# A change to a kernel

A Trainium2 kernel in raw Bass. Each change is traced through the code before it is run; then its result is given, and at the end why.

## The inputs

From the reference program:

~~~python
kernel_name = 'mk_gps_d2_gnn_r32_91c959'
~~~

The reference program's inputs, by name, type and shape:

~~~text
x: float32 [625, 256]
src: int32 [20625]
dst: int32 [20625]
edge_type_8: int32 [20625]
edge_weight1: float32 [20625, 1]
L0_gnn_basis: float32 [4, 256, 256]
L0_gnn_comp: float32 [8, 4]
L0_gnn_loop_weight: float32 [256, 256]
L0_gnn_bias_param: float32 [256]
L0_mix_Wq: float32 [256, 256]
L0_mix_bq: float32 [256]
L0_mix_Wk: float32 [256, 256]
L0_mix_bk: float32 [256]
L0_mix_Wv: float32 [256, 256]
L0_mix_bv: float32 [256]
L0_mix_Wo: float32 [256, 256]
L0_mix_bo: float32 [256]
L0_mix_W1: float32 [256, 1024]
L0_mix_b1: float32 [1024]
L0_mix_W2: float32 [1024, 256]
L0_mix_b2: float32 [256]
L0_mix_ln1_g: float32 [256]
L0_mix_ln1_b: float32 [256]
L0_mix_ln2_g: float32 [256]
L0_mix_ln2_b: float32 [256]
L0_ffn_Wr: float32 [256, 8]
L0_ffn_br: float32 [8]
L0_ffn_ln_g: float32 [8, 256]
L0_ffn_ln_b: float32 [8, 256]
L0_ffn_W1: float32 [8, 256, 1024]
L0_ffn_b1: float32 [8, 1024]
L0_ffn_W2: float32 [8, 1024, 256]
L0_ffn_b2: float32 [8, 256]
L1_gnn_W_bases: float32 [256, 128]
L1_gnn_W_comb: float32 [256, 96]
L1_gnn_b_comb: float32 [96]
L1_gnn_conv_bias: float32 [256]
L1_gnn_gn_weight: float32 [256]
L1_gnn_gn_bias: float32 [256]
L1_gnn_gn_mean_scale: float32 [256]
L1_mix_W_qk: float32 [2, 256, 256]
L1_mix_b_qk: float32 [2, 256]
L1_mix_W_v: float32 [256, 256]
L1_mix_b_v: float32 [256]
L1_mix_gamma: float32 [256]
L1_mix_beta: float32 [256]
L1_ffn_Wr: float32 [256, 64]
L1_ffn_br: float32 [64]
L1_ffn_W1: float32 [64, 256, 512]
L1_ffn_b1: float32 [64, 512]
L1_ffn_W2: float32 [64, 512, 256]
L1_ffn_b2: float32 [64, 256]
~~~

## The kernel

This version passes the check below. Parts that the changes do not touch are left out, as marked.

~~~python
from contextlib import ExitStack
import concourse.bass as bass
from concourse import mybir
F32 = mybir.dt.float32
BF16 = mybir.dt.bfloat16
I32 = mybir.dt.int32
U32 = mybir.dt.uint32
ALU = mybir.AluOpType
ACT = mybir.ActivationFunctionType
AX = mybir.AxisListType
N = 625
TP = 125
NT = N // TP
D = 256
KD = D // 128
NP = N + 1
HN = NP // 2
E = 20625
EP = 125
EC = E // EP
# ... lines 21 to 25 left out
DB = 128
NH, NK, FH = 8, 12, 32
# ... lines 28 to 30 left out
GRING = 15
EG = EC // GRING
WIN = 128
# ... lines 34 to 37 left out
EPS = 1e-5
VECS = [("bq", 2), ("b1", 8), ("bqk", 4), ("gamma", 2), ("beta", 2), ("eg", 16), ("eb", 16), ("eb1", 64)]
VCOL, _n = {}, 0
for _name, _k in VECS:
    VCOL[_name] = _n
    _n += _k
NVEC = _n
ROWS = ["bk", "bv", "bo", "b2", "ln1_g", "ln1_b", "ln2_g", "ln2_b", "gbias", "cbias", "gnw", "gnb", "gnms", "lbv"]
class Chain:
    def __init__(self, eng, sem):
        self.eng, self.sem, self.n, self.off = eng, sem, 0, None
    def mark(self, ins):
        self.n += 1
        ins.then_inc(self.sem, 1)
    def wait(self):
        self.eng.wait_ge(self.sem, self.n if self.off is None else self.off + self.n)
    def done(self, ins):
        self.mark(ins)
        self.wait()
# ... lines 57 to 61 left out
def gps_kernel(nc, a):
    with ExitStack() as ctx:
        def sb(name, shape, dt=F32):
            return ctx.enter_context(nc.sbuf_tensor(name, shape, dt))
        def sem(name):
            return ctx.enter_context(nc.semaphore(name))
        ps = ctx.enter_context(nc.psum_tensor("ps", [128, 8, 512], F32))
        iota_f = sb("iota_f", [128, N])
        ident = sb("ident", [128, 128])
# ... lines 71 to 81 left out
        apart = sb("apart", [EP, EC])
        unsorted = sb("unsorted", [EP, 1])
        loose = sb("loose", [1, 1], I32)
# ... lines 85 to 90 left out
        vecs = sb("vecs", [128, NVEC])
# ... lines 92 to 114 left out
        lwq, lwk, lwv = wq, wkv[:, :, 0:D], wkv[:, :, D:2 * D]
        x = sb("x", [TP, NT, D])
        xn = sb("xn", [TP, NT, D])
        xnT = sb("xnT", [128, KD, NP])
        xT2 = sb("xT2", [128, KD, NP])
        ya = sb("ya", [TP, NT, D])
# ... lines 121 to 125 left out
        ohf = sb("ohf", [EP, 3, N])
        stage = sb("stage", [TP, 2 * R0 * D])
# ... lines 128 to 130 left out
        big = sb("big", [128, 8, NP])
        qphi = sb("qphi", [128, KD, NP])
        kphi = sb("kphi", [TP, NT, D])
# ... lines 134 to 138 left out
        scr = sb("scr", [128, NP])
# ... lines 140 to 149 left out
        bas = yb
        basT = combT
        wgt = sb("wgt", [TP, NT, NH * NK])
        agg = big[0:TP, :, :].rearrange("p a b -> p (a b)")[:, 0:NT * 3 * DB].rearrange("p (t n) -> p t n", t=NT)
# ... lines 154 to 157 left out
        held = sb("held", [128, 1])
        gmean = tmpf[:, 0:D]
        kmax = sb("kmax", [128, KD])
        ksum = sb("ksum", [128, KD])
        lam = tmpf[:, 0:KD * D].rearrange("p (c d) -> p c d", c=KD)
# ... lines 163 to 173 left out
        flat = big[:, :, :].rearrange("p a b -> p (a b)")
# ... lines 175 to 188 left out
        run = stage[:, 0:2 * GRING * DB].rearrange("p (s d) -> p s d", d=DB)
# ... lines 190 to 197 left out
        total = flat[0:TP, 3770:3770 + E0]
        ended = flat[0:1, 3780:3780 + NBLK * E0].rearrange("p (b e) -> p b e", e=E0)
        blkf = flat[0:1, 3920:3920 + NBLK]
# ... lines 201 to 203 left out
        zerof = flat[:, 0:SPARE // 512 * D]
        xe = flat[0:CAP, 0:1024].rearrange("p (s d) -> p s d", s=4)
        ye = flat[0:CAP, 1024:2048].rearrange("p (s d) -> p s d", s=4)
        hs = flat[0:CAP, 2048:3072].rearrange("p (s d) -> p s d", s=2)
        hact = flat[:, 3072:3072 + 8 * CAP].rearrange("p (s c n) -> p s c n", s=2, c=4)
# ... lines 209 to 218 stand in the diff
        fys = nc.dram_tensor("fys", [NBLK * 128, D], F32, kind="Internal")
        ys = nc.dram_tensor("ys", [SPARE, D], F32, kind="Internal")
        msgs = nc.dram_tensor("msgs", [N * R0, D], F32, kind="Internal")
        ld_edges = sem("ld_edges")
        ld_x = sem("ld_x")
        ld_vec = sem("ld_vec")
        ld_w, ld_lw = sem("ld_w"), sem("ld_lw")
        consts_ready = sem("consts_ready")
        dchain, achain, pchain = sem("dve_step"), sem("act_step"), sem("pool_step")
        edges_ready, ed_mm, ed_low, ed_out = sem("edges_ready"), sem("ed_mm"), sem("ed_low"), sem("ed_out")
        e_oh, e_used, sums_out = sem("e_oh"), sem("e_used"), sem("sums_out")
# ... lines 230 to 236 stand in the diff
        var_ready, rstd_ready = sem("var_ready"), sem("rstd_ready")
        norm_ready = sem("norm_ready")
        tr_mm, tr_copied = sem("tr_mm"), sem("tr_copied")
        wrel_ready = sem("wrel_ready")
        h_mm, h_copied, h_stored = sem("h_mm"), sem("h_copied"), sem("h_stored")
        gathered = [sem(f"gathered{i}") for i in range(GRING)]
# ... lines 243 to 247 left out
        run_step, mx_agg = sem("run_step"), sem("mx_agg")
        r_mm, r_out, r_pre, r_exp = sem("r_mm"), sem("r_out"), sem("r_pre"), sem("r_exp")
        c_mm, c_out = sem("c_mm"), sem("c_out")
        mx_mm, mx_out, mx_kept = sem("mx_mm"), sem("mx_out"), sem("mx_kept")
        l_mm, l_out, l_pre, l_exp = sem("l_mm"), sem("l_out"), sem("l_pre"), sem("l_exp")
# ... lines 253 to 271 left out
        def row(name, parts=TP):
            return rows[0:parts, ROWS.index(name), :]
# ... lines 274 to 288 left out
        def passes(sp, i, first, w1v, w2v, c1, c2, f):
            for u in range(2):
                e = u if i is None else i * 2 + u
                if i is not None or first:
                    sp.wait_ge(moe_used, first + u - 1 if i is None else i * 2 + (first + u - 1))
                sp.dma_start(wa[:, u, 0:c1 * f].rearrange("p (c h) -> p c h", c=c1),
                             w1v[bass.ds(e, 1)].rearrange("o p c h -> p (o c) h")).then_inc(moe_w[u], 16)
                sp.dma_start(wb[:, u, 0:c2 * D].rearrange("p (c h) -> p c h", c=c2),
                             w2v[bass.ds(e, 1)].rearrange("o p c h -> p (o c) h")).then_inc(moe_w[u], 16)
# ... lines 298 to 318 left out
        def _(sp):
            for w, name in enumerate(("src", "dst", "edge_type_8")):
                by_chunk = a[name].rearrange("(c e) -> c e", e=EP)
                sp.dma_start(raw[:, w, 0, :], by_chunk[0:128]).then_inc(ld_edges, 16)
                sp.dma_start(raw[0:ROWCH[1], w, 1, :], by_chunk[128:EC]).then_inc(ld_edges, 16)
# ... lines 324 to 330 left out
            for name, src in (("bq", a["L0_mix_bq"]), ("b1", a["L0_mix_b1"]),
# ... lines 332 to 337 left out
                sp.dma_start(vecrows[VCOL[name]:VCOL[name] + v.shape[0], :], v).then_inc(ld_vec, 16)
# ... lines 339 to 373 left out
            for dst, src in ((lwq, a["L1_mix_W_qk"][0]), (lwk, a["L1_mix_W_qk"][1]), (lwv, a["L1_mix_W_v"])):
                sp.dma_start(dst[:, :, :], chunked(src)).then_inc(ld_lw, 16)
# ... lines 376 to 379 left out
            def block_weights(s, c):
# ... lines 381 to 387 left out
                sp.dma_start(fw2[:, c % 2], f2v[bass.ds(e, 1)].rearrange("o p c h -> p (o c) h")
# ... lines 389 to 392 left out
            def expert_weights(e, slot):
                sp.dma_start(ew1[:, slot], w1v[bass.ds(e, 1)].rearrange("o p c h -> p (o c) h")
                             ).then_inc(ew_loaded[slot], 16)
                sp.dma_start(ew2[:, slot], w2v[bass.ds(e, 1)].rearrange("o p c h -> p (o c) h")
                             ).then_inc(ew_loaded[slot], 16)
# ... lines 398 to 403 stand in the diff
                    expert_weights(i * 4 + q, q)
            sp.wait_ge(sparse_done, 1)
            crowded = sp.value_load(overi[0:1, 0:1], min_val=0, max_val=1)
            with sp.If(crowded > 0):
                dense_weights(sp, 0, a["L1_ffn_W1"], a["L1_ffn_W2"], E1)
            with sp.Else():
                sp.nop()
# ... lines 411 to 414 left out
        def _(pool):
            step = Chain(pool, pchain)
# ... lines 417 to 421 left out
            pool.tensor_copy(identb[:, :], ident[:, :]).then_inc(consts_ready, 1)
# ... lines 423 to 433 left out
            for c in range(EC):
                if c >= GRING:
                    pool.wait_ge(e_used, c - GRING + 4)
                pool.indirect_dma_start(gath[:, c % GRING, :], None, msgs.ap(),
                                        bass.IndirectOffsetOnAxis(ap=rowid[:, c:c + 1].bitcast(U32), axis=0)
                                        ).then_inc(gathered[c % GRING], 16)
# ... lines 440 to 456 left out
            pool.wait_ge(p_out, 2)
            pool.wait_ge(btab_stored, 16)
            slow = pool.value_load(loose[0:1, 0:1], min_val=0, max_val=E)
            with pool.If(slow > 0):
                pool.nop()
            with pool.Else():
# ... lines 463 to 469 stand in the diff
                                                bass.IndirectOffsetOnAxis(ap=srcs[:, c:c + 1].bitcast(U32),
                                                                          axis=0)).then_inc(run_loaded[g % 2], 16)
                pool.wait_ge(run_stored[0], 16 * 6)
                pool.wait_ge(run_stored[1], 16 * 5)
                for k in range(2):
                    for t in range(NT):
                        pool.indirect_dma_start(kphi[:, t, k * DB:(k + 1) * DB], None, rtab.ap(),
                                                bass.IndirectOffsetOnAxis(ap=ends[:, k, t:t + 1], axis=0)
                                                ).then_inc(ends_got, 16)
                pool.nop()
# ... lines 480 to 484 left out
        def _(pe):
# ... lines 486 to 496 left out
            pe.matmul(ps[0:EP, 3, 0:EG], ones[0:1, 0:EP], glow, start=True, stop=True).then_inc(ed_mm, 1)
# ... lines 498 to 531 left out
            def edge_pass(base, tiles, pair0, with_sums, windows):
                with pe.Fori(0, EG) as i:
                    col = pe.value_load(wincol[0:1, bass.ds(i, 1)], min_val=0,
                                        max_val=1024 - WIN) if windows else None
                    for u in range(GRING):
                        pe.wait_ge(e_oh, i * GRING + (base + u + 1))
# ... lines 538 to 587 left out
            pe.wait_ge(p_out, 1)
# ... lines 589 to 596 left out
            pe.transpose(ps[:, 1, 128:256], b1rows[:, 1, :], ident[:, :]).then_inc(tr_mm, 1)
# ... lines 598 to 603 left out
            def feature_major(w, src, j, b0, w_off=0):
                for hf in range(2):
                    for k in range(KD):
                        m = pe.matmul(ps[:, b0 + hf, 0:HN], w[:, k, w_off + j * 128:w_off + (j + 1) * 128],
                                      src[:, k, hf * HN:(hf + 1) * HN], start=(k == 0), stop=(k == KD - 1))
                return m
# ... lines 610 to 696 left out
            def dense(ne, nh, exp_src):
                h0, y0 = moe["h"], moe["y"]
                with pe.Fori(0, ne // 2) as i:
                    for u in range(2):
# ... lines 701 to 703 left out
                        for m_ in range(nh):
                            pe.wait_ge(moe_act, i * (2 * nh) + (h0 + u * nh + m_ + 1))
                            feature_major(wav, exp_src, m_, 2 * (m_ % 2)).then_inc(moe_h, 1)
# ... lines 707 to 765 left out
            for t in range(NT):
                if t >= 2:
                    pe.wait_ge(c_out, t - 1)
# ... lines 769 to 772 left out
            for hf in range(2):
                for k in range(KD):
                    m = pe.matmul(ps[:, 2 + hf, 0:HN], wbc[:, k, 0:DB], xnT[:, k, hf * HN:(hf + 1) * HN],
                                  start=(k == 0), stop=(k == KD - 1))
            cproduct(m)
            pe.wait_ge(c_out, 7)
            for t in range(NT):
                if t >= 2:
                    pe.wait_ge(c_out, 7 + t - 1)
                for s in range(NT):
                    m = pe.matmul(ps[0:TP, t % 2, 0:2 * DB], adjT[:, s, t * TP:(t + 1) * TP], bas[:, s, :],
# ... lines 784 to 789 stand in the diff
                for d in range(NT):
                    if d:
                        pe.wait_ge(mask_out, 2 * d)
                    for s in range(NT):
                        bk, off = (0, s * TP) if s < 4 else (1, 0)
                        m = pe.transpose(ps[0:TP, bk, off:off + TP], adjT[:, s, d * TP:(d + 1) * TP],
                                         ident[0:TP, 0:TP])
                    m.then_inc(mask_mm, 1)
                pe.wait_ge(mask_out, 2 * NT)
                for t in range(NT):
                    with pe.Fori(0, TP // 5) as i:
# ... lines 801 to 807 left out
                pe.wait_ge(mx_kept, N // 5)
                for t in range(NT):
                    bk, off = (0, t * 128) if t < 4 else (1, 0)
                    m = pe.transpose(ps[0:TP, bk, off:off + 128], aggmT[:, t * TP:(t + 1) * TP], ident[:, :])
                m.then_inc(mx_turned, 1)
                pe.nop()
            with pe.Else():
                pe.nop()
            pe.wait_ge(c_out, 14)
            for t in range(NT):
                m = pe.matmul(ps[:, 2, 0:D], ones[0:TP, :], ya[:, t, :], start=(t == 0), stop=(t == NT - 1))
            cproduct(m)
            pe.wait_ge(c_out, 16)
            for t in range(NT):
# ... lines 822 to 864 stand in the diff
            slots(E1)
            pe.wait_ge(put_ready, 2)
            def turn_rows(s, c):
                pe.wait_ge(xe_loaded[c % 4], 16 * (s // 4 + 1) if isinstance(s, int) else (s[0] + (c // 4 + 1)) * 16)
                if c >= 2:
                    pe.wait_ge(s_xT_out, at(s, c, -1))
                carry_waits(c % 2)
                for j in range(KD):
                    m = pe.transpose(ps[:, c % 2, j * CAP:(j + 1) * CAP], xe[:, c % 4, j * 128:(j + 1) * 128],
                                     ident[0:CAP, 0:CAP])
                m.then_inc(s_xT, 1)
            def hidden(s, c):
                pe.wait_ge(ew_loaded[c % 4], 32 * (s // 4 + 1) if isinstance(s, int) else (s[0] + (c // 4 + 1)) * 32)
# ... lines 878 to 925 left out
        def _(act):
            def sqrt_of(dst, src, count):
                act.wait_ge(var_ready, count)
                nc.scalar.activation(dst, src, ACT.Sqrt).then_inc(rstd_ready, 1)
# ... lines 930 to 942 left out
            for j in range(KD):
                act.wait_ge(m_pre, j + 1)
                nc.scalar.activation((tmpf, tmpg)[j][:, :], (tmpf, tmpg)[j][:, :], ACT.Exp).then_inc(m_exp, 1)
            for t in range(NT):
                act.wait_ge(m_pre, 3 + t)
                nc.scalar.activation(tmpr[:, (t % 2) * D:(t % 2 + 1) * D], tmpr[:, (t % 2) * D:(t % 2 + 1) * D],
                                     ACT.Exp).then_inc(m_exp, 1)
            sqrt_of(rstd[:, :], rstd[:, :], 2)
            for m_ in range(8):
                act.wait_ge(m_mm, 16 + m_)
                c = VCOL["b1"] + m_
                nc.scalar.activation(big[:, m_, :].rearrange("p (b n) -> p b n", b=2),
                                     ps[:, 2 * (m_ % 2):2 * (m_ % 2) + 2, 0:HN], ACT.Relu,
                                     bias=vecs[:, c:c + 1]).then_inc(m_relu, 1)
# ... lines 957 to 959 left out
            def gates():
                moe["r"] += 1
                act.wait_ge(r_pre, moe["r"])
                nc.scalar.activation(gate[:, :, 1:2], gate[:, :, 0:1], ACT.Exp).then_inc(r_exp, 1)
            def dense(ne, nh, func, bias_of):
                h0, y0 = 0, 2 * NT
                with act.Fori(0, ne // 2) as i:
                    for u in range(2):
                        for m_ in range(nh):
# ... lines 969 to 971 left out
                            nc.scalar.activation(big[:, m_, :].rearrange("p (b n) -> p b n", b=2),
                                                 ps[:, 2 * (m_ % 2):2 * (m_ % 2) + 2, 0:HN], func,
                                                 bias=bias_of(i, u, m_)).then_inc(moe_act, 1)
# ... lines 975 to 977 left out
            def load_block(s, c):
                n_ = no(s, c, 0)
                act.dma_start(fx[:, c % 2, :], xs.ap()[bass.ds(n_ * 128, 128), :]).then_inc(fx_loaded[c % 2], 16)
            def store_block(s, c):
                act.wait_ge(b_y_out, no(s, c, 1))
                n_ = no(s, c, 0)
                act.dma_start(fys.ap()[bass.ds(n_ * 128, 128), :], fy[:, c % 2, :]).then_inc(fy_stored[c % 2], 16)
            def block_act(s, c):
# ... lines 986 to 997 left out
                if not (isinstance(s, int) and s >= NBLK - 2):
                    act.wait_ge(b_xT, no(s, c, 1))
                    load_block(s + 2 if isinstance(s, int) else s, c + 2)
            load_block(0, 0)
            load_block(1, 1)
            block_steps(act, block_act)
            store_block(NBLK - 1, NBLK - 1)
            sqrt_of(rstd[:, :], rstd[:, :], 6)
            act.wait_ge(var_ready, 7)
# ... lines 1007 to 1030 stand in the diff
            def load_rows(s, c):
                e = s if isinstance(s, int) else s[0] * 4 + c
                act.dma_start(xe[:, c % 4, :], xs.ap()[bass.ds(e * CAP, CAP), :]).then_inc(xe_loaded[c % 4], 16)
            def keep_hidden(s, c):
                act.wait_ge(s_h, at(s, c, 1))
# ... lines 1036 to 1038 left out
            def keep_result(s, c):
                act.wait_ge(s_y, at(s, c, 1))
                if c >= 4:
                    act.wait_ge(y_stored[c % 4], 16 * (s // 4) if isinstance(s, int) else (s[0] + c // 4) * 16)
# ... lines 1043 to 1045 left out
                act.dma_start(ys.ap()[bass.ds(e * CAP, CAP), :], ye[:, c % 4, :]).then_inc(y_stored[c % 4], 16)
# ... lines 1047 to 1070 left out
        def _(dve):
            v = nc.vector
            step = Chain(dve, dchain)
# ... lines 1074 to 1076 left out
            def tt(out, p, q, op):
                return v.tensor_tensor(out, p, q, op)
            mark(v.memset(zerof[:, :], 0.0))
            step.wait()
# ... lines 1081 to 1083 left out
            step.wait()
            dve.wait_ge(ld_edges, 160)
            dve.wait_ge(consts_ready, 4)
            for h, n in enumerate(ROWCH):
# ... lines 1088 to 1092 left out
                step.wait()
# ... lines 1094 to 1121 left out
            tt(dstw[:, :].rearrange("p (g u) -> p g u", u=GRING),
               dstf[:, :].rearrange("p (g u) -> p g u", u=GRING),
               ps[0:EP, 3, 0:EG].unsqueeze(2).to_broadcast([EP, EG, GRING]), ALU.subtract).then_inc(ed_out, 1)
# ... lines 1125 to 1133 left out
            nsq = [0]
            def root(out, var, eps):
                done(v.tensor_scalar(out, var, eps, None, ALU.add))
                v.reciprocal(out, out).then_inc(var_ready, 1)
                nsq[0] += 1
                dve.wait_ge(rstd_ready, nsq[0])
            nnorm = [0]
            def layernorm(dst, src, last=True):
                for t in range(NT):
                    mark(v.bn_stats(stats[:, t, :], src[:, t, :]))
                step.wait()
                for t in range(NT):
                    mark(v.bn_aggr(mv[:, t, :], stats[:, t, :]))
                step.wait()
# ... lines 1148 to 1157 left out
                else:
                    step.wait()
# ... lines 1160 to 1178 left out
            def edge_pass(base, tiles, with_sums, windows):
                s0, s1 = tiles[0] * TP, (tiles[-1] + 1) * TP
                wn, dn = (WIN, dstw) if windows else (N, dstf)
                with dve.Fori(0, EC // GRING) as i:
                    for u in range(GRING):
                        dve.wait_ge(e_used, i * GRING + (base + u + 1))
# ... lines 1185 to 1191 left out
            def join(dst, bank, parts):
                mark(v.tensor_copy(dst[:, 0:512], ps[0:parts, bank, 0:512]))
                mark(v.tensor_copy(dst[:, 512:N], ps[0:parts, bank + 1, GAP:GAP + N - 512]))
                step.wait()
# ... lines 1196 to 1208 left out
            dve.wait_ge(e_used, EC + 3)
            mark(join(xT2[:, 0, 0:N], 0, 128))
            join(xT2[:, 1, 0:N], 2, 128).then_inc(sums_out, 1)
# ... lines 1212 to 1224 left out
            dve.wait_ge(e_used, 2 * EC + 3)
# ... lines 1226 to 1232 left out
            tt(unsorted[:, :], unsorted[:, :], over[:, :], ALU.add).then_inc(p_out, 1)
# ... lines 1234 to 1238 left out
            step.wait()
# ... lines 1240 to 1249 left out
            v.tensor_copy(ends[:, 1, :], nt2[:, :]).then_inc(p_out, 1)
            dve.wait_ge(p_out, 2)
# ... lines 1252 to 1257 left out
            for j in range(KD):
# ... lines 1259 to 1265 left out
                step.wait()
                dve.wait_ge(m_exp, j + 1)
                tt(qphi[:, j, :], qphi[:, j, :], (tmpf, tmpg)[j][:, :], ALU.add).then_inc(m_out, 1)
            for t in range(NT):
# ... lines 1270 to 1273 left out
                v.tensor_scalar(e_, kphi[:, t, :], 0.0, None, ALU.min).then_inc(m_pre, 1)
# ... lines 1275 to 1280 left out
            for j in range(KD):
                mark(tt(kvbd[:, j, :], ps[:, j, 0:128], headmask[:, :], ALU.mult))
                mark(v.tensor_copy(scr[:, j:j + 1], ps[:, j, 128:129]))
                step.wait()
# ... lines 1285 to 1297 left out
            for t in range(NT):
                dve.wait_ge(m_mm, 11 + t)
                done(tt(ya[:, t, :], ps[0:TP, t % 2, 0:D], row("bo"), ALU.add))
                tt(ya[:, t, :], ya[:, t, :], xn[:, t, :], ALU.add).then_inc(m_out, 1)
# ... lines 1302 to 1312 left out
            for t in range(NT):
                dve.wait_ge(m_mm, 24 + t)
                done(tt(yb[:, t, :], ps[0:TP, t % 2, 0:D], row("b2"), ALU.add))
                tt(yb[:, t, :], yb[:, t, :], ya[:, t, :], ALU.add).then_inc(m_out, 1)
# ... lines 1317 to 1323 left out
            def router(ne, rb, kept):
# ... lines 1325 to 1328 left out
                for k in range(2):
# ... lines 1330 to 1332 left out
                    step.wait()
                    for t in range(NT):
                        mark(v.max_index(i8[:, t, :], m8[:, t, :], cur[:, t, 0:ne]))
                    step.wait()
# ... lines 1337 to 1341 left out
                    step.wait()
# ... lines 1343 to 1347 left out
                tt(gate[:, :, 0:1], gate[:, :, 2:3], gate[:, :, 0:1], ALU.subtract).then_inc(r_pre, 1)
# ... lines 1349 to 1359 left out
                v.tensor_copy(combT[0:ne, 4 * TP:N], ps[0:ne, 7, 0:TP]).then_inc(r_out, 1)
# ... lines 1361 to 1453 left out
            for t in range(NT):
                dve.wait_ge(c_mm, t + 1)
                mark(v.tensor_copy(bas[:, t, 0:DB], ps[0:TP, t % 2, 0:DB]))
                tt(wgt[:, t, :], ps[0:TP, t % 2, DB:DB + NH * NK], bcomb[0:TP, :], ALU.add).then_inc(c_out, 1)
            dve.wait_ge(c_mm, 6)
            mark(v.tensor_copy(basT[:, 0:HN], ps[:, 2, 0:HN]))
            v.tensor_copy(basT[:, HN:N], ps[:, 3, 0:N - HN]).then_inc(c_out, 1)
            v.reciprocal(dinv[:, :], deg[:, :]).then_inc(var_ready, 1)
            nsq[0] += 1
            dve.wait_ge(rstd_ready, nsq[0])
            for t in range(NT):
                m = v.tensor_scalar(bas[:, t, DB:2 * DB], bas[:, t, 0:DB], dinv[:, t:t + 1], None, ALU.mult)
                if t < NT - 1:
                    mark(m)
            m.then_inc(c_out, 1)
            for t in range(NT):
                dve.wait_ge(c_mm, 7 + t)
                mark(v.tensor_scalar(agg[:, t, 0:DB], ps[0:TP, t % 2, DB:2 * DB], dinv[:, t:t + 1], None,
# ... lines 1472 to 1499 stand in the diff
                                    ALU.mult).then_inc(mask_out, 1)
                    v.tensor_scalar(maskb[:, d, 4 * TP:N], ps[0:TP, 1, 0:TP], 0.0, -BIG, ALU.is_equal,
                                    ALU.mult).then_inc(mask_out, 1)
                dve.sem_inc(mx_out, 1)
                for t in range(NT):
                    with dve.Fori(0, TP // 5) as i:
                        for u in range(5):
# ... lines 1507 to 1512 left out
                            v.tensor_tensor_reduce(out=scr[:, 0:N], in0=src, in1=basT[:, :], scale=1.0,
# ... lines 1514 to 1516 left out
                        v.tensor_copy(aggmT[:, bass.ds(i * 5 + t * TP, 5)], max5[:, :]).then_inc(mx_kept, 1)
                        dve.wait_ge(mx_kept, i + (t * TP // 5 + 1))
                dve.wait_ge(mx_turned, 1)
                mark_free(v.tensor_copy(agg[:, 0:4, 2 * DB:3 * DB],
                                        ps[0:TP, 0, :].rearrange("p (t d) -> p t d", t=4)))
                mark_free(v.tensor_copy(agg[:, 4, 2 * DB:3 * DB], ps[0:TP, 1, 0:DB]))
# ... lines 1523 to 1554 stand in the diff
                    mark_free(tt(got[k], got[k], miss[:, k, :].unsqueeze(2).to_broadcast([TP, NT, DB]), ALU.add))
                dve.wait_ge(mx_agg, 2)
                mark_free(tt(got[0], got[0], got[1], ALU.max))
                dve.wait_ge(mx_agg, 3)
                mark_free(tt(agg[:, :, 2 * DB:3 * DB], got[0], bas[:, :, 0:DB], ALU.max))
                dve.wait_ge(mx_agg, 4)
                dve.nop()
            weigh(8, NK)
            dve.wait_ge(c_mm, 12)
            done(v.scalar_tensor_tensor(out=gmean[:, :], in0=ps[:, 2, 0:D], scalar=1.0 / N,
# ... lines 1565 to 1567 left out
            step.wait()
# ... lines 1569 to 1573 left out
            m.then_inc(c_out, 2)
            dve.wait_ge(c_mm, 13)
            done(v.tensor_scalar(gmean[:, :], ps[:, 3, 0:D], 1.0 / N, EPS, ALU.mult, ALU.add))
            v.reciprocal(gmean[:, :], gmean[:, :]).then_inc(var_ready, 1)
            nsq[0] += 1
            dve.wait_ge(rstd_ready, nsq[0])
            done(tt(gmean[:, :], gmean[:, :], row("gnw", 128), ALU.mult))
            for t in range(NT):
                done(tt(ya[:, t, :], ya[:, t, :], gmean[0:TP, :], ALU.mult))
                done(tt(ya[:, t, :], ya[:, t, :], row("gnb"), ALU.add))
                m = v.scalar_tensor_tensor(out=x[:, t, :], in0=ya[:, t, :], scalar=0.0, in1=x[:, t, :],
                                           op0=ALU.max, op1=ALU.add)
                if t < NT - 1:
# ... lines 1587 to 1636 stand in the diff
            ask_slots(E1, sel)
            pos = ps[0:TP, 6, 0:NT * E1].rearrange("p (t e) -> p t e", t=NT)
            for k in range(2):
                done(tt(lg2[:, :, :], sel[:, k], pos, ALU.mult))
                done(v.tensor_reduce(slotf[:, :, k:k + 1], lg2[:, :, :], AX.X, ALU.add))
            done(v.tensor_reduce(over[:, :], ps[0:TP, 7, 0:E1], AX.X, ALU.max))
# ... lines 1643 to 1698 left out
            v.memset(scr[:, 0:1], 0.0).then_inc(o_ready, NT)
# ... lines 1700 to 1723 left out
~~~

## The check

Each version is built for the chip and then run in the instruction-level simulator with its race detector on. The run must end, and the outputs must be finite and agree with the reference within bounds. A version can fail by a data race, a semaphore race, a deadlock, NaN or inf, wrong values, a read of memory that it has not written, or a refusal by the build. The simulator fills memory that was never written with NaN and refuses most reads of bytes that still belong to an earlier tile.

## Change 1, to the kernel above

~~~diff
--- before.py
+++ after.py
@@ -209,10 +209,13 @@
         xeT = flat[:, 3584:3584 + 4 * CAP].rearrange("p (s c n) -> p s c n", s=2, c=2)
         ew1 = shared[:, 0:4096].rearrange("p (s c h) -> p s c h", s=4, c=KD)
         ew2 = shared[:, 4096:8192].rearrange("p (s c d) -> p s c d", s=4, c=4)
+        carry = ohf[:, :, :].rearrange("p s n -> p (s n)")[:, NT * D:NT * D + DB]
         lst = sb("lst", [128, KD, 6])
         lmv = sb("lmv", [128, KD, 2])
         lrs = sb("lrs", [128, KD])
-        smx = bas
+        lval = flat[0:TP, 1920:1920 + NT * D].rearrange("p (t d) -> p t d", t=NT)
+        smx = flat[0:TP, 1920 + NT * D:1920 + 2 * NT * D].rearrange("p (t d) -> p t d", t=NT)
+        prod = ohf[:, :, :].rearrange("p s n -> p (s n)")[:, 0:NT * D].rearrange("p (t h f) -> p t h f", t=NT, h=NH)
         rtab = nc.dram_tensor("rtab", [E, DB], F32, kind="Internal")
         btab = nc.dram_tensor("btab", [N, DB], F32, kind="Internal")
         xs = nc.dram_tensor("xs", [SPARE + 2 * N, D], F32, kind="Internal")
@@ -230,7 +233,7 @@
         p_mm, p_out = sem("p_mm"), sem("p_out")
         run_loaded = [sem("run_loaded0"), sem("run_loaded1")]
         run_stored = [sem("run_stored0"), sem("run_stored1")]
-        run_head, run_done, ends_got = sem("run_head"), sem("run_done"), sem("ends_got")
+        run_done, ends_got = sem("run_done"), sem("ends_got")
         btab_stored, mask_mm, mask_out, mx_turned = (sem("btab_stored"), sem("mask_mm"), sem("mask_out"),
                                                      sem("mx_turned"))
         adj_mm, adj_ready = sem("adj_mm"), sem("adj_ready")
@@ -398,6 +401,16 @@
             for q in range(4):
                 sp.wait_ge(b_y, NBLK)
                 expert_weights(q, q)
+            sp.wait_ge(p_out, 2)
+            slow = sp.value_load(loose[0:1, 0:1], min_val=0, max_val=E)
+            with sp.If(slow > 0):
+                sp.nop()
+            with sp.Else():
+                for g in range(EG):
+                    sp.wait_ge(run_done, g + 1)
+                    sp.dma_start(rtab.ap().rearrange("(p c) d -> p c d", c=EC)[:, g * GRING:(g + 1) * GRING, :],
+                                 run[:, (g % 2) * GRING:(g % 2 + 1) * GRING, :]).then_inc(run_stored[g % 2], 16)
+                sp.nop()
             with sp.Fori(1, E1 // 4) as i:
                 for q in range(4):
                     sp.wait_ge(s_y, i * 4 + (q - 3))
@@ -463,7 +476,6 @@
                 for g in range(EC // GRING):
                     if g >= 2:
                         pool.wait_ge(run_stored[g % 2], 16 * (g // 2))
-                        pool.wait_ge(run_head, g - 1)
                     for u in range(GRING):
                         c = g * GRING + u
                         pool.indirect_dma_start(run[:, (g % 2) * GRING + u, :], None, btab.ap(),
@@ -784,6 +796,43 @@
                                   start=(s == 0), stop=(s == NT - 1))
                 cproduct(m)
             pe.wait_ge(c_out, 12)
+            def lproduct(m):
+                m.then_inc(l_mm, 1)
+            pe.wait_ge(ld_lw, 48)
+            for j in range(KD):
+                lproduct(feature_major(lwq, xnT, j, 2 * j))
+            for j in range(KD):
+                pe.wait_ge(l_out, j + 1)
+                lproduct(feature_major(lwk, xnT, j, 2 * j))
+            for t in range(NT):
+                if t >= 2:
+                    pe.wait_ge(l_out, 4 + t - 1)
+                for k in range(KD):
+                    m = pe.matmul(ps[0:TP, 4 + t % 2, 0:D], xnT[:, k, t * TP:(t + 1) * TP], lwv[:, k, :],
+                                  start=(k == 0), stop=(k == KD - 1))
+                lproduct(m)
+            pe.wait_ge(l_out, 9)
+            for t in range(NT):
+                for j in range(KD):
+                    q = 2 * t + j
+                    m = pe.transpose(ps[0:TP, q // 4, (q % 4) * 128:(q % 4 + 1) * 128],
+                                     xT2[:, j, t * TP:(t + 1) * TP], ident[:, :])
+            lproduct(m)
+            pe.wait_ge(l_out, 10)
+            for j in range(KD):
+                for t in range(NT):
+                    m = pe.matmul(ps[:, j, 0:D], smx[:, t, j * 128:(j + 1) * 128], lval[:, t, :],
+                                  start=(t == 0), stop=(t == NT - 1))
+            lproduct(m)
+            pe.wait_ge(l_out, 11)
+            for t in range(NT):
+                if t >= 2:
+                    pe.wait_ge(l_out, 11 + t - 1)
+                for k in range(KD):
+                    m = pe.matmul(ps[0:TP, 4 + t % 2, 0:D], qphi[:, k, t * TP:(t + 1) * TP], lam[:, k, :],
+                                  start=(k == 0), stop=(k == KD - 1))
+                lproduct(m)
+            pe.wait_ge(l_out, 16)
             pe.wait_ge(p_out, 2)
             slow = pe.value_load(loose[0:1, 0:1], min_val=0, max_val=E)
             with pe.If(slow > 0):
@@ -822,43 +871,6 @@
                 m = pe.matmul(ps[:, 3, 0:D], ones[0:TP, :], yb[:, t, :], start=(t == 0), stop=(t == NT - 1))
             cproduct(m)
             pe.wait_ge(c_out, 17)
-            def lproduct(m):
-                m.then_inc(l_mm, 1)
-            pe.wait_ge(ld_lw, 48)
-            for j in range(KD):
-                lproduct(feature_major(lwq, xnT, j, 2 * j))
-            for j in range(KD):
-                pe.wait_ge(l_out, j + 1)
-                lproduct(feature_major(lwk, xnT, j, 2 * j))
-            for t in range(NT):
-                if t >= 2:
-                    pe.wait_ge(l_out, 4 + t - 1)
-                for k in range(KD):
-                    m = pe.matmul(ps[0:TP, 4 + t % 2, 0:D], xnT[:, k, t * TP:(t + 1) * TP], lwv[:, k, :],
-                                  start=(k == 0), stop=(k == KD - 1))
-                lproduct(m)
-            pe.wait_ge(l_out, 9)
-            for t in range(NT):
-                for j in range(KD):
-                    q = 2 * t + j
-                    m = pe.transpose(ps[0:TP, q // 4, (q % 4) * 128:(q % 4 + 1) * 128],
-                                     big[:, j, t * TP:(t + 1) * TP], ident[:, :])
-            lproduct(m)
-            pe.wait_ge(l_out, 10)
-            for j in range(KD):
-                for t in range(NT):
-                    m = pe.matmul(ps[:, j, 0:D], smx[:, t, j * 128:(j + 1) * 128], kphi[:, t, :],
-                                  start=(t == 0), stop=(t == NT - 1))
-            lproduct(m)
-            pe.wait_ge(l_out, 11)
-            for t in range(NT):
-                if t >= 2:
-                    pe.wait_ge(l_out, 11 + t - 1)
-                for k in range(KD):
-                    m = pe.matmul(ps[0:TP, 4 + t % 2, 0:D], qphi[:, k, t * TP:(t + 1) * TP], lam[:, k, :],
-                                  start=(k == 0), stop=(k == KD - 1))
-                lproduct(m)
-            pe.wait_ge(l_out, 16)
             turn(xn, norm_ready, 6)
             turned()
             router(E1, wr1, b2e1, xnT)
@@ -1007,24 +1019,12 @@
             nc.scalar.activation(dinv[:, :], dinv[:, :], ACT.Sqrt).then_inc(rstd_ready, 1)
             act.wait_ge(c_out, 5)
             act.dma_start(node_major(btab.ap()), bas[:, :, 0:DB]).then_inc(btab_stored, 16)
-            act.wait_ge(p_out, 2)
-            slow = act.value_load(loose[0:1, 0:1], min_val=0, max_val=E)
-            with act.If(slow > 0):
-                act.nop()
-            with act.Else():
-                for g in range(EC // GRING):
-                    act.wait_ge(run_done, g + 1)
-                    act.dma_start(rtab.ap().rearrange("(p c) d -> p c d", c=EC)[:, g * GRING:(g + 1) * GRING, :],
-                                  run[:, (g % 2) * GRING:(g % 2 + 1) * GRING, :]).then_inc(run_stored[g % 2], 16)
-                act.nop()
-            act.wait_ge(var_ready, 8)
-            nc.scalar.activation(gmean[:, :], gmean[:, :], ACT.Sqrt).then_inc(rstd_ready, 1)
             for j in range(KD):
                 act.wait_ge(l_pre, j + 1)
-                nc.scalar.activation(big[:, j, 0:N], big[:, j, 0:N], ACT.Exp, bias=kmax[:, j:j + 1],
+                nc.scalar.activation(xT2[:, j, 0:N], xT2[:, j, 0:N], ACT.Exp, bias=kmax[:, j:j + 1],
                                      accum_out=ksum[:, j:j + 1]).then_inc(l_exp, 1)
-            act.wait_ge(var_ready, 9)
-            nc.scalar.activation(lrs[:, :], lrs[:, :], ACT.Sqrt).then_inc(rstd_ready, 1)
+            sqrt_of(lrs[:, :], lrs[:, :], 8)
+            sqrt_of(gmean[:, :], gmean[:, :], 9)
             sqrt_of(rstd[:, :], rstd[:, :], 10)
             gates()
             act.wait_ge(xs_put, 320)
@@ -1472,28 +1472,80 @@
                                      ALU.mult))
                 v.tensor_copy(agg[:, t, DB:2 * DB], ps[0:TP, t % 2, 0:DB]).then_inc(c_out, 1)
             ya4 = ya[:, :, :].rearrange("p t (h f) -> p t h f", h=NH)
-            pr = scr[0:TP, 0:2 * D].rearrange("p (s h f) -> p s h f", s=2, h=NH)
             def weigh(k0, k1):
+                for k in range(k0, k1):
+                    w = wgt[:, :, :].rearrange("p t (h k) -> p t h k", h=NH)[:, :, :, k:k + 1].to_broadcast(
+                        [TP, NT, NH, FH])
+                    g = agg[:, :, k * FH:(k + 1) * FH].unsqueeze(2).to_broadcast([TP, NT, NH, FH])
+                    if k == 0:
+                        done(tt(ya4, w, g, ALU.mult))
+                        done(tt(ya[:, :, :], ya[:, :, :], row("cbias").unsqueeze(1).to_broadcast([TP, NT, D]),
+                                ALU.add))
+                    else:
+                        done(tt(prod, w, g, ALU.mult))
+                        m = tt(ya4, ya4, prod, ALU.add)
+                        if k < NK - 1:
+                            done(m)
+                        else:
+                            m.then_inc(c_out, 2)
+                            dve.wait_ge(c_out, 14)
+            def queries_and_keys():
+                for j in range(KD):
+                    dve.wait_ge(l_mm, j + 1)
+                    c = VCOL["bqk"] + j
+                    v.tensor_scalar(qphi[:, j, :].rearrange("p (b n) -> p b n", b=2), ps[:, 2 * j:2 * j + 2, 0:HN],
+                                    vecs[:, c:c + 1], None, ALU.add).then_inc(l_out, 1)
+                for j in range(KD):
+                    dve.wait_ge(l_mm, 3 + j)
+                    c = VCOL["bqk"] + 2 + j
+                    done(v.tensor_scalar(xT2[:, j, :].rearrange("p (b n) -> p b n", b=2),
+                                         ps[:, 2 * j:2 * j + 2, 0:HN], vecs[:, c:c + 1], None, ALU.add))
+                    v.tensor_reduce(kmax[:, j:j + 1], xT2[:, j, 0:N], AX.X, ALU.max, negate=True
+                                    ).then_inc(l_pre, 1)
+                    dve.wait_ge(l_exp, j + 1)
+                    v.reciprocal(ksum[:, j:j + 1], ksum[:, j:j + 1]).then_inc(l_out, 1)
+            def values():
                 for t in range(NT):
-                    for k in range(k0, k1):
-                        w = wgt[:, t, :].rearrange("p (h k) -> p h k", h=NH)[:, :, k:k + 1].to_broadcast(
-                            [TP, NH, FH])
-                        g = agg[:, t, k * FH:(k + 1) * FH].unsqueeze(1).to_broadcast([TP, NH, FH])
-                        if k == 0:
-                            done(tt(ya4[:, t], w, g, ALU.mult))
-                            done(tt(ya[:, t, :], ya[:, t, :], row("cbias"), ALU.add))
-                        else:
-                            done(tt(pr[:, 0], w, g, ALU.mult))
-                            m = tt(ya4[:, t], ya4[:, t], pr[:, 0], ALU.add)
-                            if t == NT - 1 and k == NK - 1:
-                                m.then_inc(c_out, 2)
-                                dve.wait_ge(c_out, 14)
-                            else:
-                                done(m)
+                    dve.wait_ge(l_mm, 5 + t)
+                    tt(lval[:, t, :], ps[0:TP, 4 + t % 2, 0:D], row("lbv"), ALU.add).then_inc(l_out, 1)
+                dve.wait_ge(l_mm, 10)
+                mark(v.tensor_copy(smx[:, 0:4, :], ps[0:TP, 0:2, :].rearrange("p b (t d) -> p (b t) d", t=2)))
+                v.tensor_copy(smx[:, 4, :], ps[0:TP, 2, 0:D]).then_inc(l_out, 1)
+            def make_lambda():
+                dve.wait_ge(l_mm, 11)
+                for j in range(KD):
+                    mark(v.tensor_scalar(lam[:, j, :], ps[:, j, 0:D], ksum[:, j:j + 1], None, ALU.mult))
+                step.wait()
+                for j in range(KD):
+                    mark(v.bn_stats(lst[:, j, :], lam[:, j, :]))
+                step.wait()
+                for j in range(KD):
+                    mark(v.bn_aggr(lmv[:, j, :], lst[:, j, :]))
+                step.wait()
+                root(lrs[:, :], lmv[:, :, 1:2].rearrange("p t o -> p (t o)"), EPS)
+                done(tt(lrs[:, :], lrs[:, :], vecs[:, VCOL["gamma"]:VCOL["gamma"] + KD], ALU.mult))
+                for j in range(KD):
+                    done(v.tensor_scalar(lam[:, j, :], lam[:, j, :], lmv[:, j, 0:1], lrs[:, j:j + 1], ALU.subtract,
+                                         ALU.mult))
+                    m = v.tensor_scalar(lam[:, j, :], lam[:, j, :], vecs[:, VCOL["beta"] + j:VCOL["beta"] + j + 1],
+                                        None, ALU.add)
+                    if j < KD - 1:
+                        mark(m)
+                m.then_inc(l_out, 1)
+            def add_lambda():
+                for t in range(NT):
+                    dve.wait_ge(l_mm, 12 + t)
+                    tt(x[:, t, :], x[:, t, :], ps[0:TP, 4 + t % 2, 0:D], ALU.add).then_inc(l_out, 1)
+                dve.wait_ge(l_out, 16)
             dve.wait_ge(c_out, 12)
-            weigh(0, 8)
+            counts = step.n, nsq[0]
             slow = dve.value_load(loose[0:1, 0:1], min_val=0, max_val=E)
             with dve.If(slow > 0):
+                weigh(0, 8)
+                queries_and_keys()
+                values()
+                make_lambda()
+                add_lambda()
                 for d in range(NT):
                     dve.wait_ge(mask_mm, 1 + d)
                     v.tensor_scalar(maskb[:, d, 0:4 * TP], ps[0:TP, 0, 0:4 * TP], 0.0, -BIG, ALU.is_equal,
@@ -1523,32 +1575,32 @@
                 dve.wait_ge(mx_agg, 2)
                 dve.nop()
             with dve.Else():
-                def chunk_max(c, slot, before, k):
-                    mk = bass.ds(k[0] * 30 + k[1], 1) if isinstance(k, tuple) else slice(k, k + 1)
-                    m = v.scalar_tensor_tensor(out=run[:, slot, :], in0=run[:, before, :], scalar=apart[:, mk],
-                                               in1=run[:, slot, :], op0=ALU.add, op1=ALU.max)
-                    m.then_inc(run_step, 1)
-                    dve.wait_ge(run_step, k[0] * 30 + k[1] if isinstance(k, tuple) else k)
-                    return m
-                def group(g, i=None):
+                step.n, nsq[0] = counts
+                def group(g):
                     half = g % 2
-                    dve.wait_ge(run_loaded[half], 16 * GRING * (g // 2 + 1) if i is None
-                                else (i + 1) * (16 * GRING))
+                    dve.wait_ge(run_loaded[half], 16 * GRING * (g // 2 + 1))
                     for u in range(GRING):
-                        slot = half * GRING + u
-                        if i is None and g == 0 and u == 0:
-                            continue
-                        k = g * GRING + u if i is None else (i, half * GRING + u)
-                        chunk_max(None, slot, (slot - 1) % (2 * GRING), k)
-                        if u == 0:
-                            v.memset(held[:, :], 0.0).then_inc(run_head, 1)
-                    v.memset(held[:, :], 0.0).then_inc(run_done, 1)
-                group(0)
-                group(1)
-                with dve.Fori(1, 5) as i:
-                    group(0, i)
-                    group(1, i)
-                group(10)
+                        c, slot = g * GRING + u, half * GRING + u
+                        if c:
+                            v.scalar_tensor_tensor(out=run[:, slot, :], in0=run[:, slot - 1, :] if u else carry,
+                                                   scalar=apart[:, c:c + 1], in1=run[:, slot, :], op0=ALU.add,
+                                                   op1=ALU.max).then_inc(run_step, 1)
+                            dve.wait_ge(run_step, c)
+                    v.tensor_copy(carry, run[:, slot, :]).then_inc(run_done, 1)
+                    dve.wait_ge(run_done, g + 1)
+                for g in range(4):
+                    group(g)
+                    weigh(2 * g, 2 * g + 2)
+                group(4)
+                queries_and_keys()
+                group(5)
+                values()
+                group(6)
+                make_lambda()
+                group(7)
+                add_lambda()
+                for g in range(8, EG):
+                    group(g)
                 dve.wait_ge(ends_got, 160)
                 got = [kphi[:, :, k * DB:(k + 1) * DB] for k in range(2)]
                 for k in range(2):
@@ -1587,50 +1639,6 @@
                     done(m)
             m.then_inc(c_out, 1)
             dve.wait_ge(c_out, 17)
-            for j in range(KD):
-                dve.wait_ge(l_mm, j + 1)
-                c = VCOL["bqk"] + j
-                v.tensor_scalar(qphi[:, j, :].rearrange("p (b n) -> p b n", b=2), ps[:, 2 * j:2 * j + 2, 0:HN],
-                                vecs[:, c:c + 1], None, ALU.add).then_inc(l_out, 1)
-            for j in range(KD):
-                dve.wait_ge(l_mm, 3 + j)
-                c = VCOL["bqk"] + 2 + j
-                done(v.tensor_scalar(big[:, j, :].rearrange("p (b n) -> p b n", b=2),
-                                     ps[:, 2 * j:2 * j + 2, 0:HN], vecs[:, c:c + 1], None, ALU.add))
-                v.tensor_reduce(kmax[:, j:j + 1], big[:, j, 0:N], AX.X, ALU.max, negate=True
-                                ).then_inc(l_pre, 1)
-                dve.wait_ge(l_exp, j + 1)
-                v.reciprocal(ksum[:, j:j + 1], ksum[:, j:j + 1]).then_inc(l_out, 1)
-            for t in range(NT):
-                dve.wait_ge(l_mm, 5 + t)
-                tt(kphi[:, t, :], ps[0:TP, 4 + t % 2, 0:D], row("lbv"), ALU.add).then_inc(l_out, 1)
-            dve.wait_ge(l_mm, 10)
-            mark(v.tensor_copy(smx[:, 0:4, :], ps[0:TP, 0:2, :].rearrange("p b (t d) -> p (b t) d", t=2)))
-            v.tensor_copy(smx[:, 4, :], ps[0:TP, 2, 0:D]).then_inc(l_out, 1)
-            dve.wait_ge(l_mm, 11)
-            for j in range(KD):
-                mark(v.tensor_scalar(lam[:, j, :], ps[:, j, 0:D], ksum[:, j:j + 1], None, ALU.mult))
-            step.wait()
-            for j in range(KD):
-                mark(v.bn_stats(lst[:, j, :], lam[:, j, :]))
-            step.wait()
-            for j in range(KD):
-                mark(v.bn_aggr(lmv[:, j, :], lst[:, j, :]))
-            step.wait()
-            root(lrs[:, :], lmv[:, :, 1:2].rearrange("p t o -> p (t o)"), EPS)
-            done(tt(lrs[:, :], lrs[:, :], vecs[:, VCOL["gamma"]:VCOL["gamma"] + KD], ALU.mult))
-            for j in range(KD):
-                done(v.tensor_scalar(lam[:, j, :], lam[:, j, :], lmv[:, j, 0:1], lrs[:, j:j + 1], ALU.subtract,
-                                     ALU.mult))
-                m = v.tensor_scalar(lam[:, j, :], lam[:, j, :], vecs[:, VCOL["beta"] + j:VCOL["beta"] + j + 1],
-                                    None, ALU.add)
-                if j < KD - 1:
-                    mark(m)
-            m.then_inc(l_out, 1)
-            for t in range(NT):
-                dve.wait_ge(l_mm, 12 + t)
-                tt(x[:, t, :], x[:, t, :], ps[0:TP, 4 + t % 2, 0:D], ALU.add).then_inc(l_out, 1)
-            dve.wait_ge(l_out, 16)
             layernorm(xn, x)
             turn(xnT)
             router(E1, rb1, sel)
~~~

### Trace

1. Hunks in order.
 - Aliases: `carry` = ohf columns 1280:1408, `prod` = ohf 0:1280, `lval` = flat 1920:3200, `smx` = flat 3200:4480 (was `bas`).
 - Semaphore `run_head` goes.
 - SP gains the eleven stores of `run` to `rtab`, after the first four expert loads.
 - Pool loses `wait_ge(run_head, g - 1)`.
 - PE: the `lproduct` block (banks 0-5) moves from after c_out 17 to after c_out 12. It transposes `xT2` in place of `big` and reads `lval` in place of `kphi`.
 - ACT: the store loop goes, Exp now works on `xT2`, and the lrs and gmean square roots change to var_ready 8 and 9.
 - DVE: `weigh` runs all t at once, the lambda work becomes four functions called in both branches, and the chunk max is unrolled with `carry`.
 - DVE: the old lambda block after c_out 17 goes.

2. Alias sizes. ohf is [125, 3, 625] = 1875 columns. `prod` takes 5*256 = 1280 and `carry` ends at 1408, so they are disjoint and inside. flat has 8*626 = 5008 columns. `agg` ends at 5*3*128 = 1920, `lval` at 3200 and `smx` at 4480. `total`, `ended` and `blkf` overlap `smx`, but they are sized by E0 and NBLK, the earlier expert layer. `xe`, `ye` and the rest are loaded after `act.wait_ge(xs_put, 320)`, later than `smx`'s last use. No memory is added.

3. Does dropping `run_head` expose a slot? Old code read slot (slot-1) mod 30 across halves. Now u = 0 reads `carry`. For g = 0, c = 1..14 read slots 0..13, and `tensor_copy(carry, run[:, 14, :])` increments run_done to 1 after run_step 14 has been waited for. SP waits run_done 1, then stores half 0 with run_stored[0] += 16. Pool at g = 2 waits run_stored[0] >= 16, so its gather into slots 0..14 follows both the store and DVE's last read. Group 1 reads carry and slots 15..28 as in0, never slot 14. Closed.

4. Middle and last trips. g = 5, u = 0: c = 75, slot 15, in0 = carry. The copy that wrote it was waited for by `dve.wait_ge(run_done, 5)`. run_step is 74 before and 75 after, matching the wait for c. g = 10: c = 150..164, run_loaded[0] >= 16*15*6 = 1440, run_done 11. Stores are six in half 0 and five in half 1, matching Pool's 96 and 80. Can a later gather fill run_loaded early? Group g+2's gathers need store g, which needs run_done g+1, which follows DVE's load wait. The same chain keeps two stores on one run_stored semaphore from overlapping.

5. Is SP free to serve the stores? Before them it waits `b_y, NBLK`, work of the earlier layer, then p_out 2. No SP load printed after the stores is needed by the lambda or conv stages: `ld_lw` was issued before. The following Fori waits s_y, which belongs to later experts. The waits inside DVE's `group` need only Pool, Pool needs btab_stored from ACT and, from g = 2, run_stored from these stores, and ACT issues the btab store after var_ready 7 and c_out 5, both of which DVE raises before its groups. No cycle there.

6. Cycle between PE and DVE? PE after c_out 12 runs to l_out 16 before its branch. DVE in the Else branch finishes groups and `weigh` without PE, then meets l_mm in order: 1-2 queries, 3-4 keys, 5-9 values, 10 turned, 11 product, 12-16 results. DVE raises l_out 2, 4, 9, 10, 11, 16. PE's waits j+1, 4+t-1, 9, 10, 11, 11+t-1, 16 match those. In the slow branch DVE calls the same functions before `mask_mm`, and PE also reaches the masks after l_out 16. Closed on both sides.

7. PSUM banks. Queries use banks 0-1 and 2-3. Their former readers are the `agg` copies (c_out 12) and the basT copy (c_out 6). Keys rewrite a pair only after l_out j+1. Values alternate 4 and 5, with t = 2 waiting l_out 5. Turning writes banks 0, 1, 2 after l_out 9, hence after the key reads. The smx copies at l_out 10 free banks 0 and 1 for the product. Mean matmul in bank 2 comes after l_out 16. No collision shows.

8. xT2 as key buffer: `[128, KD, NP]` accepts the 2 by 313 view. DVE writes it, waits through `done`, reduces and raises l_pre. ACT applies Exp and raises l_exp, which DVE waits for before l_out 3 and 4. PE's transposes sit behind l_out 9. Any reader of its earlier content lies in left-out lines, and no printed conv line reads xT2 by name.

9. `kphi` is now gathered into by Pool during the lambda work; lval moved to flat, so `got` is untouched. `bas` is read by the final max in Else, and smx no longer overwrites it. `yb` is bas, and PE reads it for the second mean only after its squares. `qphi` is written after c_out 12, while run, rtab and kphi are the only gather targets. Whether left-out aliases such as `miss` share qphi, tmpf or ohf cannot be settled here.

10. lam and gmean share tmpf. Order is reversed: lam first. PE's last read of lam is l_mm 16, waited for in `add_lambda`, and gmean is written after `weigh(8, NK)`. Closed.

11. Square roots. DVE enters with nsq = 7. `root(lrs)` gives var_ready 8, ACT's first after the Exps. gmean gives 9, rstd 10. ACT order is Exp, Exp, lrs, gmean, rstd, the same as DVE's order in both branches.

12. Does `step.n` agree after the branches? weigh over k 0..7 gives 2 + 7*2 = 16 either way. Queries give 2 and values 1. make_lambda gives 2+2+2+1+1+2+1 = 11, add_lambda 0. Both reach counts + 30, and nsq + 1. The restore at Else is `step.n, nsq[0] = counts`. The printed branch tails use `mark_free`, with mx_agg. Shared code afterwards waits the right number.

13. `weigh` operands: w has free steps 96, 12, 0; g has 384, 0, 1; out has 256, 32, 1. That is three free dims, which the Trainium skill's page on DVE scalar operands names for the tensor_tensor layout (three 3-D patterns). All start at partition 0. k 0..7 reads agg columns 0:256, written by c_out 12, while k 8..11 reads 256:384, after mx_agg 4. The k = 11 add raises c_out by 2 to 14. Each same-engine dependence has a wait: `done` for the product, then for the sum. That matters because the skill's Vector page says its DRAIN does not make a read after write safe.

14. x receives lambda before the conv result. `x = max(ya,0) + x` only adds, so the order changes rounding alone, and xn and xnT are not recomputed until after both.

15. make_lambda's j = 0 last add is only marked, but j = 1's `done` waits past it before l_out 11. Stores on SP read `run` with the same pattern ACT used. The skill's DMA page says completion is the full semaphore count, which Pool waits for.

16. Weighing: the riskiest new access is Pool's refill of a run half without `run_head`. It is closed by the carry copy raising run_done before SP's store, and by Pool's run_stored wait. Next come the moved buffers, where only unseen aliases leave doubt. Counts, banks and branch totals agree, so the forecast is that the version passes.

Verdict before the run: it passes the check (chance of passing: 84 in 100).

### Result

The version passed the check.

## Why change 1 passed

A near version failed with a data race:

~~~text
RaceCondition: Single-core race (core 0)
WRITE(stage) without proper synchronization with prior op READ(stage) which is DVE instruction #1327, but this WRITE is only synchronized with DVE instructions through #1322. The current op is SDMA packets on SWDGE queue 0 (qPoolDynamic) engines 9,10,11,12,13 (#229 on engine 0).
[cut]
~~~

From that version to this one:

~~~diff
--- before.py
+++ after.py
@@ -210,4 +210,5 @@
         ew1 = shared[:, 0:4096].rearrange("p (s c h) -> p s c h", s=4, c=KD)
         ew2 = shared[:, 4096:8192].rearrange("p (s c d) -> p s c d", s=4, c=4)
+        carry = ohf[:, :, :].rearrange("p s n -> p (s n)")[:, NT * D:NT * D + DB]
         lst = sb("lst", [128, KD, 6])
         lmv = sb("lmv", [128, KD, 2])
@@ -233,5 +234,5 @@
         run_loaded = [sem("run_loaded0"), sem("run_loaded1")]
         run_stored = [sem("run_stored0"), sem("run_stored1")]
-        run_head, run_done, ends_got = sem("run_head"), sem("run_done"), sem("ends_got")
+        run_done, ends_got = sem("run_done"), sem("ends_got")
         btab_stored, mask_mm, mask_out, mx_turned = (sem("btab_stored"), sem("mask_mm"), sem("mask_out"),
                                                      sem("mx_turned"))
@@ -476,5 +477,4 @@
                     if g >= 2:
                         pool.wait_ge(run_stored[g % 2], 16 * (g // 2))
-                        pool.wait_ge(run_head, g - 1)
                     for u in range(GRING):
                         c = g * GRING + u
@@ -1583,11 +1583,10 @@
                         c, slot = g * GRING + u, half * GRING + u
                         if c:
-                            v.scalar_tensor_tensor(out=run[:, slot, :], in0=run[:, (slot - 1) % (2 * GRING), :],
+                            v.scalar_tensor_tensor(out=run[:, slot, :], in0=run[:, slot - 1, :] if u else carry,
                                                    scalar=apart[:, c:c + 1], in1=run[:, slot, :], op0=ALU.add,
                                                    op1=ALU.max).then_inc(run_step, 1)
                             dve.wait_ge(run_step, c)
-                        if u == 0:
-                            v.memset(held[:, :], 0.0).then_inc(run_head, 1)
-                    v.memset(held[:, :], 0.0).then_inc(run_done, 1)
+                    v.tensor_copy(carry, run[:, slot, :]).then_inc(run_done, 1)
+                    dve.wait_ge(run_done, g + 1)
                 for g in range(4):
                     group(g)
~~~

The easiest place to break is Pool's refill of a `run` half whose last slot the next group's head still needs. Here `v.tensor_copy(carry, run[:, slot, :]).then_inc(run_done, 1)` takes that value out first. SP stores the half only after `run_done`. Pool refills it only after `run_stored`. Hence `in0=run[:, slot - 1, :] if u else carry` never reads across halves.

The near version kept `(slot - 1) % (2 * GRING)`, so group 1's head reads slot 14. Its `run_head` memset ran under `if u == 0:` in group 0 too, where the earlier kernel did `continue`. The count became g+1 after group g's head, while Pool still waited `g - 1`. At g = 2 the wait for 1 is met by group 0's head, and the store wait covers only group 0. Nothing then orders the gather into slot 14 after group 1's head read.

The message fits: a `qPoolDynamic` write to `stage`, which holds `run`, against DVE read #1327, ordered only through #1322. It does not name the group; a head read of the previous half is likely.

The deciding rule is from the code and message: an overwrite by another engine needs a wait that cannot be met before the last reader has completed.

On a chip. No chip run of this version is shown, and a pass in the simulator leaves that open.

The trace in hindsight. The forecast was right. Steps 3 and 4 decided it, by following the carry copy through `run_done` and `run_stored` to the refill.
Step 6 is false in "finishes groups and `weigh` without PE": only groups 0 to 4 and `weigh` for k 0 to 7 precede the first l_mm wait; groups 5 to 10 are interleaved or follow.
Step 9 is false in "gathered into by Pool during the lambda work": the `kphi` gathers wait for `run_stored` 96 and 80, the former needing `run_done` 11, after `add_lambda`. It also wrongly lists `rtab` as a gather target: SP's stores write it, and the `kphi` gathers read from it.
Steps 8 and 9 left aliases in unprinted lines open; the pass settles these for the simulator's run only.

To carry over. When the first trip of a ring pipeline is rewritten, recount what each semaphore holds after trip 0 against the consumer's wait, and check that the wait proves the last cross-half read is finished.
